# A change to a kernel

A Trainium2 kernel in raw Bass. Each change is traced through the code before it is run; then its result is given, and at the end why.

## The inputs

From the reference program:

~~~python
kernel_name = 'mk_conv_seq_d2_conv_nchw512_3912d8'
~~~

The reference program's inputs, by name, type and shape:

~~~text
x: float32 [8, 512, 32, 32]
L0_conv_Wq: float32 [512, 512]
L0_conv_bq: float32 [512]
L0_conv_Wk: float32 [512, 512]
L0_conv_bk: float32 [512]
L0_conv_Wv: float32 [512, 512]
L0_conv_bv: float32 [512]
L0_conv_Wo: float32 [512, 512]
L0_conv_bo: float32 [512]
L0_conv_Wsp: float32 [8, 512]
L0_conv_bsp: float32 [8]
L0_conv_Wse1: float32 [32, 512]
L0_conv_bse1: float32 [32]
L0_conv_Wse2: float32 [512, 32]
L0_conv_bse2: float32 [512]
L0_conv_gamma: float32 [512]
L0_conv_beta: float32 [512]
L1_conv_PE: float32 [32, 32, 32]
L1_conv_Wq: float32 [256, 512]
L1_conv_bq: float32 [256]
L1_conv_Wk: float32 [256, 512]
L1_conv_bk: float32 [256]
L1_conv_Wv: float32 [512, 512]
L1_conv_bv: float32 [512]
L1_conv_W1: float32 [512, 512]
L1_conv_b1: float32 [512]
L1_conv_W2: float32 [512, 512]
L1_conv_b2: float32 [512]
~~~

## The kernel

This version passes the check below. Parts that the changes do not touch are left out, as marked.

~~~python
from contextlib import ExitStack
import concourse.bass as bass
from concourse import mybir
F32 = mybir.dt.float32
F32R = mybir.dt.float32r
ALU = mybir.AluOpType
ACT = mybir.ActivationFunctionType
AX_X = mybir.AxisListType.X
P = 128
B, C, H, W = 8, 512, 32, 32
N = H * W
HALF = 512
NH = N // HALF
CC = C // P
HEADS = 8
PAIRS = HEADS // 2
D = C // HEADS
NT = N // P
TILES = 2 * NT
GT = TILES // NH
SE = C // 16
# ... lines 22 to 30 left out
FIRST = 0
# ... lines 32 to 39 left out
def layer0(nc, x, w_qkv, w_out, vec, w_sp, b_sp, w_se1, b_se1, w_se2, ident_d, mask_d, y):
    with ExitStack() as ctx:
# ... lines 42 to 45 left out
        def sem(name):
            return ctx.enter_context(nc.semaphore(name))
# ... lines 48 to 51 left out
        vecs = sb("vecs0", [P, len(V0) * CC])
        eps = sb("eps", [P, 1])
        bias = sb("bias", [P, 2])
        wsp = sb("wsp", [P, CC, HEADS])
        bsp = sb("bsp", [HEADS, 2])
        wse1 = sb("wse1", [P, CC, SE])
# ... lines 58 to 62 left out
        xf = sb("xf", [P, CC, N])
# ... lines 64 to 77 left out
        full = sb("full", [P, HALF])
        high = [sb(f"qk_high{o}", [P, N], F32R) for o in range(2)]
        low = [sb(f"qk_low{o}", [P, N], F32R) for o in range(2)]
        q1 = [sb(f"q1_{j}", [P, N], F32R) for j in range(2)]
        k1 = [sb(f"k1_{j}", [P, N], F32R) for j in range(2)]
        qk2 = sb("qk2", [D + 4, 2, 2, N], F32R)
        q2, k2 = ([qk2[:, o, j, :] for j in range(2)] for o in range(2))
        vt = sb("vt0", [P, NT, P])
        prob = sb("prob", [P, 2, N])
        pt = sb("pt", [P, 2, NT, HALF])
        nmax = sb("nmax0", [P, TILES])
        zsum = sb("zsum0", [P, TILES])
        zinv = sb("zinv0", [P, TILES])
        zdiag = sb("zdiag", [P, 2, HALF])
        zrow = sb("zrow", [P, HALF])
        ps_s = [ps(f"ps_s{i}", [P, N]) for i in range(2)]
# ... lines 94 to 101 stand in the diff
        x_in = sem("x_in")
        wqk_in, wv_in = sem("wqk_in"), sem("wv_in")
        mask_out = sem("mask_out")
        mask_in = sem("mask_in")
        q_in, k_in = sem("q_in"), sem("k_in")
        y_out = sem("y_out")
        sp_ps = sem("sp_ps")
        sp_e = sem("sp_e")
        mask_ok = sem("mask_ok")
        pool_ok = sem("pool_ok")
        se1_ps, hid_ok, se2_ps, sez_ok, see_ok = (sem(n) for n in ("se1_ps", "hid_ok", "se2_ps", "sez_ok", "see_ok"))
        cw_ok = sem("cw_ok")
        xf_ok = sem("xf_ok")
        qk_ps = sem("qk_ps")
        full_ok = sem("full_ok")
# ... lines 117 to 120 left out
        v_ok = sem("v_ok")
# ... lines 122 to 129 left out
        zrow_ok = sem("zrow_ok")
# ... lines 131 to 145 left out
        def vec_at(name, c):
            return vecs[:, V0[name] + c:V0[name] + c + 1]
        def halves(t, g):
            return t[:, g * HALF:(g + 1) * HALF]
        QK_AT = {i: [] for i in range(TILES)}
        for n in range(4 * CC):
            QK_AT[1 + n // 2 if n < 4 else n - 1 if n != 8 else n].append((n // CC, n % CC))
        ENDS = {i: n for i in range(TILES) for n, c in QK_AT[i] if c == CC - 1}
        SP_AT = (1, 2)
        POOL_AT = range(CC)
        SQUEEZE_AT, EXCITE_AT, GATE_AT = 10, 11, 12
        PARTS = NH * CC
        PART_AT = (3, 4, 5, 8, 9, 10, 11, 12)
        PSUM_QK = (1, 1, 0, 0)
# ... lines 160 to 168 stand in the diff
                    sp.dma_start(wqk[:], w_qkv[pair, :, :, 0:2 * P].rearrange("o p c n -> (o p) c n")).then_inc(wqk_in, 16)
                def load_v(pair):
                    sp.dma_start(wv[:], w_qkv[pair, :, :, 2 * P:].rearrange("o p c n -> (o p) c n")).then_inc(wv_in, 16)
                load_qk(slice(0, 1))
                load_v(slice(0, 1))
                sp.dma_start(ident[:], ident_d).then_inc(ident_in, 16)
                sp.dma_start(wo[:], w_out).then_inc(wo_in, 16)
                sp.wait_ge(const_ok, 1)
                def gates(k, nxt):
                    sp.wait_ge(mask_ok, k + 1)
                    sp.dma_start(mask_d[:, 1:4, :], mrow[:]).then_inc(mask_out, 16)
                    sp.dma_start(mask_d[:, 0:1, :], mrow[:, 0:1, :]).then_inc(mask_out, 16)
# ... lines 181 to 187 stand in the diff
                        sp.wait_ge(s_ps, k * TILES)
                    sp.wait_ge(low_ok, k * 4 + 2)
                    for j in range(2):
                        own = slice(D * j, D * j + D)
# ... lines 192 to 197 stand in the diff
                    sp.wait_ge(low_ok, k * 4 + 4)
                    for j in range(2):
                        own = slice(D * j, D * j + D)
                        sp.dma_start(k1[j][0:D, :].bitcast(F32), high[1][own, :].bitcast(F32)).then_inc(k_in, 16)
# ... lines 202 to 216 stand in the diff
                                     yt[:, c, :]).then_inc(y_out, 16)
                sp.wait_ge(y_out, B * CC * 16 + 1)
                sp.wait_ge(x_in, (B + 1 + CC) * 16)
                sp.wait_ge(wqk_in, (B * PAIRS + 2) * 16)
                sp.wait_ge(wv_in, (B * PAIRS + 1) * 16)
                sp.wait_ge(mask_in, (B * PAIRS + 1) * MASK_COPIES)
                sp.wait_ge(q_in, (B * PAIRS + 1) * COPIES)
                sp.wait_ge(k_in, (B * PAIRS + 1) * COPIES)
            @block.tensor
            def _(pe):
                def spatial(k, g):
                    if g:
                        pe.wait_ge(sp_e, k * 2 + 1)
                    elif k is not FIRST:
                        pe.wait_ge(v_ok, (k * PAIRS) * 2)
                    if k is not FIRST:
                        pe.wait_ge(x_in, (k + CC) * 16)
                    for c in range(CC):
                        if k is FIRST:
                            pe.wait_ge(x_in, (c + 1) * 16)
                        mm = pe.matmul(ps_p[0:HEADS, :], wsp[:, c, :], halves(xraw[:, c, :], g),
                                       start=c == 0, stop=c == CC - 1)
                    mm.then_inc(sp_ps, 1)
                def squeeze(k):
                    pe.wait_ge(pool_ok, (k + 1) * CC)
                    for c in range(CC):
                        mm = pe.matmul(ps_o[0:SE, 0:1], wse1[:, c, :], pooled[:, c:c + 1],
                                       start=c == 0, stop=c == CC - 1)
                    mm.then_inc(se1_ps, 1)
                def excite(k):
                    pe.wait_ge(hid_ok, k + 1)
                    for c in range(CC):
                        mm = pe.matmul(ps_o[:, 1 + c:2 + c], wse2[:, c * P:(c + 1) * P], hid[:],
                                       start=True, stop=True)
                    mm.then_inc(se2_ps, 1)
                def quarter(k, n, c, dst):
                    if n == 0 and c == 0:
                        pe.wait_ge(wqk_in, (k + 1) * 16)
                    mm = pe.matmul(dst, wqk[:, c, n // NH * P:(n // NH + 1) * P], halves(xf[:, c, :], n % NH),
                                   start=c == 0, stop=c == CC - 1)
                    if c == CC - 1:
                        mm.then_inc(qk_ps, 1)
                def queries_keys(k, n):
                    for c in range(CC):
                        quarter(k, n, c, halves(ps_s[PSUM_QK[n]], n % NH))
# ... lines 262 to 274 stand in the diff
                        j, t = i % 2, i // 2
                        if i >= 2:
                            pe.wait_ge(exp_ok, it * TILES + i - 1)
                        for g in range(NH):
                            pe.matmul(halves(ps_s[j], g), q1[j][:, t * P:(t + 1) * P], halves(k1[j], g),
                                      start=True, stop=False)
                            mm = pe.matmul(halves(ps_s[j], g), q2[j][:, t * P:(t + 1) * P], halves(k2[j], g),
                                           start=False, stop=True)
                        mm.then_inc(s_ps, 1)
                    def turn(i):
                        pe.wait_ge(exp_ok, it * TILES + i + 1)
                        for h, copied in ((0, pt_a), (1, pt_d)):
                            if i:
                                pe.wait_ge(copied, it * TILES + i)
# ... lines 289 to 292 left out
                    def weigh(g):
                        end = GT * g + GT - 1
                        pe.wait_ge(pt_a, it * TILES + end + 1)
                        pe.wait_ge(pt_d, it * TILES + end + 1)
                        if g:
                            pe.wait_ge(at_ok, it * NH + g)
                            if last:
                                pe.wait_ge(sez_ok, b + 2)
                        else:
                            pe.wait_ge(v_ok, it * 2 + 2)
                        for m in range(NT):
                            for j in range(2):
                                own = slice(D * j, D * j + D)
                                pe.matmul(ps_o[own, :], vt[:, m, own], pt[:, j, m, :],
                                          start=m == 0, stop=m == NT - 1)
                        pe.wait_ge(diag_ok, it * TILES + end + 1)
                        if last:
                            pe.wait_ge(part_ok, b * PARTS + (PARTS if g else 3))
                        else:
                            pe.wait_ge(full_ok, (it + 1) * 4 + 2 * g + 2)
                        for j in range(2):
                            mm = pe.matmul(ps_p[D * j:D * j + D, :], ones[:], zdiag[:, j, :], start=True, stop=True)
                        mm.then_inc(o_ps, 1)
                    def part(n):
                        if n == 0:
                            pe.wait_ge(wo_in, 16)
                            pe.wait_ge(at_ok, it * NH)
                            pe.wait_ge(sp_e, b * 2 + 4)
                        elif PART_AT[n - 1] < GT <= PART_AT[n]:
                            pe.wait_ge(zrow_ok, it * NH + 2)
                        else:
                            pe.wait_ge(part_ok, b * PARTS + n)
                        for c in range(CC - 1):
                            mm = pe.matmul(ps_p[:], wo[:, c, n // NH * P:(n // NH + 1) * P],
# ... lines 327 to 335 stand in the diff
                                part(PART_AT.index(i))
                            if i == SQUEEZE_AT:
                                pe.wait_ge(at_ok, it * NH + 1)
                                squeeze(b + 1)
                            if i == EXCITE_AT:
                                excite(b + 1)
                        else:
                            for n, c in QK_AT[i]:
                                if c == 0 and n == 0:
                                    pe.wait_ge(v_ok, it * 2 + 2)
                                elif c == 0 and n == 2:
                                    pe.wait_ge(zrow_ok, it * NH + 2)
# ... lines 348 to 359 stand in the diff
                        turn(i)
                        filler(i)
                        if i == GT - 1:
# ... lines 363 to 373 stand in the diff
                for n in range(4):
                    queries_keys(0, n)
                pe.wait_ge(ident_in, 16)
                with pe.Fori(0, B) as b:
                    with pe.Fori(0, PAIRS - 1) as p:
                        attend(pe.snap(b * PAIRS + p), False)
                    it = pe.snap(b * PAIRS + PAIRS - 1)
                    attend(it, True)
                    for g in range(NH):
                        if g:
                            pe.wait_ge(at_ok, (b + 1) * NH * PAIRS)
                        for o in range(CC - 1):
# ... lines 386 to 390 left out
                    for g in range(NH):
# ... lines 392 to 399 left out
                    for g in range(NH):
# ... lines 401 to 415 left out
            def _(act):
                def spatial(k, g):
                    act.wait_ge(sp_ps, k * 2 + g + 1)
                    act.activation(halves(gate, g), ps_p[0:HEADS, :], ACT.Exp, bias=bsp[:, 1:2],
# ... lines 420 to 427 left out
                def gated(k, c):
                    if c == 0:
                        act.wait_ge(cw_ok, k + 1)
                    if k is not FIRST:
                        act.wait_ge(part_ok, (k - 1) * PARTS + NH * (c + 1))
                    act.activation(xf[:, c, :], xraw[:, c, :], ACT.Identity, scale=cw[:, c:c + 1]).then_inc(xf_ok, 1)
                def biases(p):
                    act.activation(bias[:, 0:1], vecs[:, bass.ds(p + V0["bq"], 1)], ACT.Identity, scale=SCALE0)
                    act.activation(bias[:, 1:2], vecs[:, bass.ds(p + V0["bk"], 1)], ACT.Identity).then_inc(bias_ok, 1)
                def quarter(k, n, src):
                    if n == 0:
                        act.wait_ge(bias_ok, k + 1)
                    act.wait_ge(qk_ps, k * 4 + n + 1)
                    if n or k is not FIRST:
                        act.wait_ge(low_ok, k * 4 + n)
                    if n < NH:
                        ins = act.activation(full[:], src, ACT.Identity, bias=bias[:, 0:1], scale=SCALE0)
                    else:
                        ins = act.activation(full[:], src, ACT.Identity, bias=bias[:, 1:2])
                    ins.then_inc(full_ok, 1)
                def queries_keys(k, n):
                    quarter(k, n, halves(ps_s[PSUM_QK[n]], n % NH))
# ... lines 450 to 456 stand in the diff
                        if i >= 2:
                            act.wait_ge(t_ps, (it * TILES + i) * 2 - 2)
                        act.activation(prob[:, i % 2, :], ps_s[i % 2][:], ACT.Exp, bias=nmax[:, i:i + 1],
                                       accum_out=zsum[:, i:i + 1]).then_inc(exp_ok, 1)
                    def copy_t(i):
                        act.wait_ge(t_ps, (it * TILES + i) * 2 + 1)
                        q = i // 2 % 4
                        act.activation(pt[:, i % 2, 0:4, q * P:(q + 1) * P],
                                       ps_t[:, 0:HALF].rearrange("p (m n) -> p m n", m=4),
                                       ACT.Identity).then_inc(pt_a, 1)
                    def copy_z(g):
                        act.wait_ge(o_ps, it * NH + g + 2)
# ... lines 469 to 487 stand in the diff
                        elif last and i == SQUEEZE_AT:
                            squeeze(b + 1)
                        elif last and i == GATE_AT:
                            excite(b + 1)
# ... lines 492 to 498 stand in the diff
                squeeze(0)
                excite(0)
                act.sem_inc(y_out, 1)
                act.sem_inc(zrow_ok, 1)
                for c in range(CC):
                    gated(FIRST, c)
                biases(0)
                for n in range(4):
                    queries_keys(FIRST, n)
                with act.Fori(0, B) as b:
                    with act.Fori(0, PAIRS - 1) as p:
                        attend(act.snap(b * PAIRS + p), p, False)
                    it = act.snap(b * PAIRS + PAIRS - 1)
                    attend(it, None, True)
                    gated(b + 1, CC - 1)
                    for n in range(2):
                        queries_keys(it + 1, n)
                    for c in range(CC):
                        act.wait_ge(cen_ok, b * CC + c + 1)
                        act.activation(attn[:, c, :], yt[:, c, :], ACT.Square).then_inc(sq_ok, 1)
                        if c >= CC - 2:
                            queries_keys(it + 1, c)
                    act.wait_ge(var_ps, b + 1)
                    act.activation(std[:], ps_t[:, 0:NT], ACT.Sqrt, bias=eps[:]).then_inc(std_ok, 1)
                    act.wait_ge(rstd_ps, b + 1)
                    act.activation(total[:], ps_t[:], ACT.Identity).then_inc(rstd_ok, 1)
            @block.vector
# ... lines 526 to 532 stand in the diff
                    ins.then_inc(dchain, 1)
                    dve.wait_ge(dchain, k * STEPS + ch[0])
                def pool(k, c):
                    dve.wait_ge(x_in, c * 16 + 16 if k is FIRST else (k + CC) * 16)
                    dve.tensor_reduce(pooled[:, c:c + 1], xraw[:, c, :], AX_X, ALU.add).then_inc(pool_ok, 1)
                def excite(k):
                    dve.wait_ge(se2_ps, k + 1)
                    dve.tensor_tensor(sez[:], ps_o[:, 1:1 + CC], vecs[:, V0["bse2"]:V0["bse2"] + CC],
                                      ALU.add).then_inc(sez_ok, 1)
                    dve.wait_ge(see_ok, k + 1)
                    link(dve.tensor_scalar(sez[:], sez[:], 1.0, None, ALU.add), k)
                    dve.reciprocal(cw[:], sez[:]).then_inc(cw_ok, 1)
                def mask(k, steps):
                    for n in steps:
                        part = slice(n % 4 * N // 4, (n % 4 + 1) * N // 4)
                        if n < 4:
                            dve.wait_ge(sp_e, k * 2 + n // 2 + 1)
                            link(dve.tensor_scalar(gate[:, part], gate[:, part], 1.0, None, ALU.add), k)
                            last = dve.reciprocal(gate[:, part], gate[:, part])
                        elif n == 4:
# ... lines 553 to 560 left out
                        elif n == 5:
# ... lines 562 to 584 left out
                def split(k, n):
                    own = (n // NH, n % NH)
                    dve.wait_ge(full_ok, k * 4 + n + 1)
# ... lines 588 to 591 left out
                def part(b, n):
                    o, g = n // NH, n % NH
# ... lines 594 to 596 left out
                    dve.scalar_tensor_tensor(halves(yt[:, o, :], g), ps_p[:], vec_at("bo", o), halves(xf[:, o, :], g),
# ... lines 598 to 603 left out
                def attend(it, p, last):
                    def maxima(i):
                        dve.wait_ge(s_ps, it * TILES + i + 1)
                        dve.tensor_reduce(nmax[:, i:i + 1], ps_s[i % 2][:], AX_X, ALU.max,
                                          negate=True).then_inc(max_ok, 1)
                    def copy_t(i):
                        q = i // 2 % 4
                        dve.wait_ge(t_ps, (it * TILES + i) * 2 + 2)
                        dve.tensor_copy(pt[:, i % 2, 4:8, q * P:(q + 1) * P],
                                        ps_t[:, HALF:N].rearrange("p (m n) -> p m n", m=4)).then_inc(pt_d, 1)
                        dve.reciprocal(zinv[:, i:i + 1], zsum[:, i:i + 1]).then_inc(zinv_ok, 1)
                    def place(g):
                        dve.wait_ge(zrow_ok, it * NH + g + 2)
                        dst = attn[:, bass.ds(p, 1), g * HALF:(g + 1) * HALF].rearrange("p o n -> p (o n)")
                        dve.tensor_tensor(dst, ps_o[:], zrow[:], ALU.mult).then_inc(mul_ok, 1)
                        dve.wait_ge(mul_ok, it * NH + g + 1)
                        dve.tensor_scalar(dst, dst, vecs[:, bass.ds(p + V0["bv"], 1)], None,
# ... lines 621 to 623 left out
                    for i in range(TILES):
                        if i < TILES - 2:
                            maxima(i + 2)
                        copy_t(i)
                        if i == GT:
                            place(0)
                        if last and i in POOL_AT:
                            pool(b + 1, i)
                        if last and i == GATE_AT:
                            excite(b + 1)
                        if not last and i - 1 in ENDS:
                            split(it + 1, ENDS[i - 1])
                        if last and i in PART_AT:
                            part(b, PART_AT.index(i))
                        if last and i in MASK_AT:
                            mask(b + 1, MASK_AT[i])
                    place(1)
                dve.memset(mean_w[:], 1.0 / C)
                dve.memset(ones[:], 1.0)
# ... lines 643 to 649 stand in the diff
                excite(0)
                for steps, n in ((range(4), 0), ((4, 5), 1), ((6, 7, 8), 2), ((), 3)):
                    mask(0, steps)
                    split(0, n)
                with dve.Fori(0, B) as b:
                    with dve.Fori(0, PAIRS - 1) as p:
                        attend(dve.snap(b * PAIRS + p), p, False)
                    it = dve.snap(b * PAIRS + PAIRS - 1)
                    ch[0] = 0
                    attend(it, PAIRS - 1, True)
                    assert ch[0] == STEPS, ch[0]
                    for c in range(CC):
                        dve.wait_ge(wo_ps, b * CC + c + 1)
                        dve.wait_ge(part_ok, b * PARTS + NH * (c + 1))
# ... lines 664 to 668 left out
                        split(it + 1, n)
                    dve.wait_ge(mean_ps, b + 1)
                    for c in range(CC):
                        dve.tensor_tensor(yt[:, c, :], yt[:, c, :], ps_t[:], ALU.subtract).then_inc(cen_ok, 1)
                    split(it + 1, 2)
                    dve.wait_ge(sq_ok, b * CC + 2)
                    add_up(b * SUMS + CC - 1, attn, 1)
                    split(it + 1, 3)
                    for c in range(2, CC):
                        dve.wait_ge(sq_ok, b * CC + c + 1)
                        add_up(b * SUMS + CC - 1, attn, c)
                    dve.wait_ge(std_ok, b + 1)
                    dve.reciprocal(istd[:], std[:]).then_inc(istd_ok, 1)
# ... lines 682 to 688 stand in the diff
                        for i in range(TILES):
                            if i % GT == 0:
                                pool.wait_ge(o_ps, it * NH + i // GT + 1)
                            pool.wait_ge(zinv_ok, it * TILES + i + 1)
                            q = i // 2 % 4
                            pool.tensor_tensor(zdiag[:, i % 2, q * P:(q + 1) * P], ident[:],
                                               zinv[:, i:i + 1].broadcast_to([P, P]), ALU.mult).then_inc(diag_ok, 1)
                    for c in range(CC):
                        pool.wait_ge(sq_ok, b * CC + c + 1)
                        pool.tensor_tensor(yt[:, c, :], yt[:, c, :], vec_at("gamma", c).broadcast_to([P, N]),
                                           ALU.mult).then_inc(gamma_ok, 1)
                    pool.wait_ge(rstd_ok, b + 1)
                    for c in range(CC):
# ... lines 702 to 706 left out
def layer1(nc, y, w_qkv, w1_d, w2_d, vec, bv_d, pe_d, out):
    with ExitStack() as ctx:
# ... lines 709 to 712 left out
        def sem(name):
            return ctx.enter_context(nc.semaphore(name))
        w1 = sb("w1", [P, CC, C])
        w2 = sb("w2", [P, CC, C])
        vecs = sb("vecs1", [P, len(V1) * CC])
# ... lines 718 to 726 left out
        vt = [sb(f"vt1_{u}", [P, NT, P]) for u in range(2)]
# ... lines 728 to 734 left out
        nmax = sb("nmax1", [P, TILES])
        nms = sb("nms", [P, TILES])
        zsum = sb("zsum1", [P, TILES])
        zinv = sb("zinv1", [P, TILES])
        ps_s = [ps(f"ps1_s{i}", [P, N]) for i in range(2)]
        ps_o = ps("ps1_o", [P, N])
        ps_p = ps("ps1_p", [P, N])
        const_in = sem("const1_in")
        mlp_in = sem("mlp_in")
        x_in = sem("x1_in")
# ... lines 745 to 750 left out
        full_ok, high_ok, low_ok = sem("full1_ok"), sem("high1_ok"), sem("low1_ok")
        v_ok = sem("v1_ok")
# ... lines 753 to 759 left out
        at_ok = sem("at1_ok")
        part_ps = sem("part1_ps")
        part_ok = sem("part1_ok")
        h_ps = sem("h_ps")
        z01_ok, z23_ok, zc_ok, e_ok, num_ok, ln_ok, inv_ok = (
            sem(n) for n in ("z01_ok", "z23_ok", "zc_ok", "e_ok", "num_ok", "ln_ok", "inv1_ok"))
        mish_ok = sem("mish_ok")
        r_ps = sem("r_ps")
        res_ok = sem("res1_ok")
        zn_ok = sem("zn_ok")
        newton_ok = sem("newton_ok")
        MOVES = 16 * 16
# ... lines 772 to 778 stand in the diff
            @block.sync
            def _(sp):
                sp.dma_start(wpair[0][:], w_qkv[0]).then_inc(w_in[0], 16)
                sp.dma_start(xin[:], y[0]).then_inc(x_in, 16)
                for dst, src in ((vecs, vec), (pos, pe_d)):
                    sp.dma_start(dst[:], src).then_inc(const_in, 16)
                sp.dma_start(bv[:], bv_d.partition_broadcast(P)).then_inc(const_in, 16)
                sp.dma_start(wpair[1][:], w_qkv[1]).then_inc(w_in[1], 16)
                for dst, src in ((w1, w1_d), (w2, w2_d)):
                    sp.dma_start(dst[:], src).then_inc(mlp_in, 16)
                def operands(k, u):
                    for q_at, k_at, part, ready in (((0, 1), (0, 2), high, high_ok), ((2, 3), (1, 3), low, low_ok)):
                        sp.wait_ge(ready, k + 1)
                        for j in range(2):
                            for at in q_at:
                                sp.dma_start(qs[u][j][at * DQ:(at + 1) * DQ, :].bitcast(F32),
                                             part[DQ * j:DQ * j + DQ, :].bitcast(F32)).then_inc(op_in, 16)
                            for at in k_at:
                                sp.dma_start(ks[u][j][at * DQ:(at + 1) * DQ, :].bitcast(F32),
                                             part[QS1 + DQ * j:QS1 + DQ * j + DQ, :].bitcast(F32)).then_inc(op_in, 16)
# ... lines 799 to 801 left out
                operands(0, 0)
                sp.sem_inc(out_done, 1)
                with sp.Fori(0, B) as b:
                    nxt = sp.snap((b + 1) % B)
                    for u in range(PAIRS):
                        it = sp.snap(b * PAIRS + u)
                        weights(it, u)
                        if u == 0:
                            sp.wait_ge(out_done, b * CC * 16 + 1)
                            sp.dma_start(res[:], y[bass.ds(b, 1)].rearrange("o p c n -> (o p) c n")).then_inc(r_in, 16)
                        if u == PAIRS - 1:
                            sp.dma_start(xin[:], y[bass.ds(nxt, 1)].rearrange("o p c n -> (o p) c n")).then_inc(x_in, 16)
                        operands(it + 1, (u + 1) % 2)
                    for c in range(CC):
                        sp.wait_ge(res_ok, b * CC + c + 3)
                        sp.dma_start(out[bass.ds(b, 1), c * P:(c + 1) * P, :].rearrange("o p n -> (o p) n"),
                                     res[:, c, :]).then_inc(out_done, 16)
                sp.wait_ge(out_done, B * CC * 16 + 1)
                sp.wait_ge(x_in, (B + 1) * 16)
# ... lines 821 to 824 left out
            def _(pe):
                def chunk_product(dst, w, src, done):
                    for g in range(NH):
                        for c in range(CC):
                            mm = pe.matmul(halves(dst, g), w(c), halves(src(c), g), start=c == 0, stop=c == CC - 1)
                    mm.then_inc(done, 1)
                def qk_quarter(k, u, n):
                    g = n // 2
                    for c in range(2 * (n % 2), 2 * (n % 2) + 2):
                        mm = pe.matmul(halves(ps_p, g), wpair[u % 2][:, c, 0:P], halves(xin[:, c, :], g),
# ... lines 835 to 837 left out
                def v_tiles(k, u, tiles):
                    for m in tiles:
                        for c in range(CC):
                            mm = pe.matmul(ps_p[:, m * P:(m + 1) * P], xin[:, c, m * P:(m + 1) * P],
                                           wpair[u % 2][:, c, P:2 * P], start=c == 0, stop=c == CC - 1)
                    if m == NT - 1:
                        mm.then_inc(v_ps, 1)
                def scores(it, u, t, first_of=None):
                    for j in range(2):
                        if first_of is not None:
                            pe.wait_ge(res_ok, first_of * CC + j + 1)
                        pe.wait_ge(exp_ok, it * TILES + 2 * t + j + 1)
                        for g in range(NH):
                            mm = pe.matmul(halves(ps_s[j], g), ks[u % 2][j][:, t * P:(t + 1) * P],
                                           halves(qs[u % 2][j], g), start=True, stop=True)
                        mm.then_inc(s_ps, 1)
                def weigh(it, t):
# ... lines 855 to 857 left out
                    for g in range(NH):
# ... lines 859 to 862 left out
                pe.wait_ge(x_in, 16)
# ... lines 864 to 866 left out
                pe.wait_ge(full_ok, 1)
                v_tiles(0, 0, range(V_MLP))
                with pe.Fori(0, B) as b:
                    def part(it, n):
                        if n == 0:
                            pe.wait_ge(mlp_in, 2 * 16)
                            pe.wait_ge(v_ok, it + 1)
                        elif n >= 2:
                            pe.wait_ge(part_ok, b * PARTS + n - 1)
                        for c in range(CC - 1):
                            mm = pe.matmul(halves(ps_p, n % 2), w1[:, c, n // 2 * P:(n // 2 + 1) * P],
                                           halves(attn[:, c, :], n % 2), start=c == 0, stop=c == CC - 2)
                        mm.then_inc(part_ps, 1)
                    for u in range(PAIRS):
                        it = pe.snap(b * PAIRS + u)
                        k, last = it + 1, u == PAIRS - 1
                        if u == 0:
                            pe.wait_ge(op_in, (it + 1) * MOVES)
                            scores(it, u, 0, first_of=b)
                            v_tiles(it, 0, range(V_MLP, NT))
                        for t in range(NT):
                            if t < NT - 1:
                                scores(it, u, t + 1)
                            elif not last:
# ... lines 891 to 896 left out
                            if 0 <= n < 4:
                                if n == 0:
                                    pe.wait_ge(v_ok, it + 1)
                                    pe.wait_ge(w_in[(u + 1) % 2], (b * 2 + (u + 1) // 2 + 1) * 16)
                                    if last:
                                        pe.wait_ge(x_in, (b + 2) * 16)
                                        pe.wait_ge(part_ok, (b + 1) * PARTS)
                                qk_quarter(k, u + 1, n)
                            elif not last and t < V_STEP + len(V_TILES):
                                if t == V_STEP:
                                    pe.wait_ge(full_ok, it + 2)
                                v_tiles(k, u + 1, V_TILES[t - V_STEP])
                    pe.wait_ge(at_ok, (b + 1) * PAIRS + 1)
                    for o in range(2):
                        for g in range(NH):
                            mm = pe.matmul(halves(ps_s[o], g), w1[:, CC - 1, o * P:(o + 1) * P],
                                           halves(attn[:, CC - 1, :], g), start=True, stop=True)
                        mm.then_inc(h_ps, 1)
                    for o in range(2, CC):
                        pe.wait_ge(z01_ok, b * 2 + o - 1)
# ... lines 917 to 925 stand in the diff
                                pe.wait_ge(z23_ok, b * 2 + o + 1)
                            for g in range(NH):
                                mm = pe.matmul(halves(ps_s[o], g), w2[:, c, o * P:(o + 1) * P], halves(hid[:, c, :], g),
                                               start=c == 0, stop=c == CC - 1)
                            if c == CC - 1:
                                mm.then_inc(r_ps, 1)
                    for o in range(2, CC):
                        pe.wait_ge(res_ok, b * CC + o + 1)
                        chunk_product(ps_s[o % 2], lambda c: w2[:, c, o * P:(o + 1) * P],
                                      lambda c: hid[:, c, :], r_ps)
            @block.scalar
            def _(act):
                act.sem_inc(exp_ok, 2)
                act.sem_inc(at_ok, 1)
                act.wait_ge(const_in, 3 * 16)
                def exps(it, t):
                    for j in range(2):
                        i = 2 * t + j
                        act.wait_ge(nms_ok, it * TILES + i + 1)
                        act.wait_ge(o_ps, it * NT + t + 1)
                        act.activation(prob[:, t % 2, j, :], ps_s[j][:], ACT.Exp, bias=nms[:, i:i + 1],
                                       scale=SCALE1, accum_out=zsum[:, i:i + 1]).then_inc(exp_ok, 1)
                def qk_high(k):
                    act.wait_ge(full_ok, k + 1)
                    if k is not FIRST:
                        act.wait_ge(op_in, k * MOVES)
                    act.activation(high[:], full[:], ACT.Identity).then_inc(high_ok, 1)
                def part(b, n):
                    act.wait_ge(part_ps, b * PARTS + n + 1)
                    o = n // 2
                    act.activation(halves(hid[:, o, :], n % 2), halves(ps_p, n % 2), ACT.Identity,
                                   bias=vecs[:, V1["b1"] + o:V1["b1"] + o + 1]).then_inc(part_ok, 1)
                qk_high(FIRST)
                with act.Fori(0, B) as b:
                    exps(act.snap(b * PAIRS), 0)
                    for u in range(PAIRS):
                        it = act.snap(b * PAIRS + u)
# ... lines 963 to 973 left out
                    def hidden(c):
                        act.wait_ge(h_ps, b * CC + c + 1)
                        act.activation(hid[:, c, :], ps_s[c % 2][:], ACT.Identity,
                                       bias=vecs[:, V1["b1"] + c:V1["b1"] + c + 1]).then_inc(z23_ok, 1)
# ... lines 978 to 992 left out
            def _(dve):
# ... lines 994 to 996 left out
                dve.wait_ge(const_in, 3 * 16)
                def qk_full(k, u):
                    dve.wait_ge(qk_ps, k + 1)
                    dve.scalar_tensor_tensor(full[:], ps_p[:], vecs[:, V1["bqk"] + u:V1["bqk"] + u + 1],
                                             pos[:], ALU.add, ALU.add).then_inc(full_ok, 1)
# ... lines 1002 to 1004 left out
                def pair_values(k, u):
                    dve.wait_ge(v_ps, k + 1)
                    dve.tensor_tensor(vt[u % 2][:], ps_p[:].rearrange("p (m n) -> p m n", m=NT),
                                      bv[:, u * P:(u + 1) * P].rearrange("p (o n) -> p o n", o=1)
                                      .broadcast_to([P, NT, P]), ALU.add).then_inc(v_ok, 1)
                def maxima(it, t):
                    for j in range(2):
                        i = 2 * t + j
                        dve.wait_ge(s_ps, it * TILES + i + 1)
                        dve.tensor_reduce(nmax[:, i:i + 1], ps_s[j][:], AX_X, ALU.max,
                                          negate=True).then_inc(max_ok, 1)
                        dve.wait_ge(max_ok, it * TILES + i + 1)
                        dve.tensor_scalar(nms[:, i:i + 1], nmax[:, i:i + 1], SCALE1, None,
                                          ALU.mult).then_inc(nms_ok, 1)
                def scaled(it, u, t):
                    dve.wait_ge(exp_ok, it * TILES + 2 * t + 4)
# ... lines 1021 to 1023 left out
                    for j in range(2):
                        last = dve.tensor_scalar(vs[:, t % 2, j, :], vt[u % 2][:, t, D * j:D * j + D],
# ... lines 1026 to 1029 left out
                with dve.Fori(0, B) as b:
                    first_pair = dve.snap(b * PAIRS)
                    maxima(first_pair, 0)
                    pair_values(first_pair, 0)
                    for u in range(PAIRS):
                        it = dve.snap(b * PAIRS + u)
                        last = u == PAIRS - 1
                        for t in range(NT):
# ... lines 1038 to 1042 left out
                            elif not last:
# ... lines 1044 to 1048 left out
                    def bounded(c):
                        if c < 2:
                            dve.wait_ge(h_ps, b * CC + c + 1)
                            dve.wait_ge(part_ok, b * PARTS + NH * (c + 1))
                            dve.tensor_tensor(hid[:, c, :], ps_s[c][:], hid[:, c, :], ALU.add).then_inc(z01_ok, 1)
# ... lines 1054 to 1090 left out
                    for c in range(CC):
                        dve.wait_ge(r_ps, b * CC + c + 1)
                        dve.scalar_tensor_tensor(res[:, c, :], ps_s[c % 2][:], vecs[:, V1["b2"] + c:V1["b2"] + c + 1],
                                                 res[:, c, :], ALU.add, ALU.add).then_inc(res_ok, 1)
def build(nc, x, w0_qkv, w0_out, vec0, w_sp, b_sp, w_se1, b_se1, w_se2, ident, w1_qkv, w1, w2, vec1, bv1, pos, out):
    mask_d = nc.dram_tensor("mask_rows", (HEADS, 4, N), F32, kind="Internal").ap()
    y = nc.dram_tensor("layer0_out", (B, P, CC, N), F32, kind="Internal").ap()
    layer0(nc, x, w0_qkv, w0_out, vec0, w_sp, b_sp, w_se1, b_se1, w_se2, ident, mask_d, y)
    layer1(nc, y, w1_qkv, w1, w2, vec1, bv1, pos, out)
def kernel(**inputs):
# ... lines 1101 to 1109 left out
    l0 = {k: arr(f"L0_conv_{k}") for k in ("Wq", "Wk", "Wv", "Wo", "Wsp", "Wse1", "Wse2", "bq", "bk", "bv", "bo",
                                            "bsp", "bse1", "bse2", "gamma", "beta")}
# ... lines 1112 to 1116 left out
    given = {
# ... lines 1118 to 1121 left out
        "w_sp": turned(l0["Wsp"]),
        "b_sp": np.ascontiguousarray(l0["bsp"].reshape(HEADS, 1)),
        "w_se1": turned(l0["Wse1"]),
# ... lines 1125 to 1140 left out
~~~

## The check

Each version is built for the chip and then run in the instruction-level simulator with its race detector on. The run must end, and the outputs must be finite and agree with the reference within bounds. A version can fail by a data race, a semaphore race, a deadlock, NaN or inf, wrong values, a read of memory that it has not written, or a refusal by the build. The simulator fills memory that was never written with NaN and refuses most reads of bytes that still belong to an earlier tile.

## Change 1, to the kernel above

~~~diff
--- before.py
+++ after.py
@@ -94,8 +94,10 @@
         ps_t = ps("ps_t", [P, N])
         ps_o = ps("ps_o", [P, HALF])
         ps_p = ps("ps_p", [P, HALF])
+        v_dst = (ps_s[1][:, 0:HALF], ps_p[:])
         wo_dst = (ps_s[0], ps_s[1], ps_t, ps_s[0])
         const_in = sem("const_in")
+        wsp_in = sem("wsp_in")
         ident_in = sem("ident_in")
         wo_in = sem("wo_in")
         const_ok = sem("const_ok")
@@ -160,9 +162,10 @@
         with nc.Block() as block:
             @block.sync
             def _(sp):
+                sp.dma_start(wsp[:], w_sp).then_inc(wsp_in, 16)
                 for c in range(CC):
                     sp.dma_start(xraw[:, c, :], x[0, :, c, :]).then_inc(x_in, 16)
-                for dst, src in ((wsp[:], w_sp), (bsp[:, 0:1], b_sp), (vecs[:], vec), (wse1[:], w_se1),
+                for dst, src in ((bsp[:, 0:1], b_sp), (vecs[:], vec), (wse1[:], w_se1),
                                  (bse1[:], b_se1), (wse2[:], w_se2)):
                     sp.dma_start(dst, src).then_inc(const_in, 16)
                 def load_qk(pair):
@@ -181,7 +184,7 @@
                     sp.wait_ge(xf_ok, (k + 1) * CC)
                     sp.dma_start(xraw[:], x[nxt].rearrange("o p c n -> (o p) c n")).then_inc(x_in, 16)
                     sp.wait_ge(mask_out, (k + 1) * 32)
-                def operands(k, p, own_pair, nxt):
+                def query_operands(k, own_pair):
                     if k is not FIRST:
                         sp.wait_ge(v_ps, k * 2)
                         load_v(own_pair)
@@ -192,6 +195,7 @@
                         sp.dma_start(q1[j][0:D, :].bitcast(F32), high[0][own, :].bitcast(F32)).then_inc(q_in, 16)
                         sp.dma_start(q1[j][D:P, :].bitcast(F32), low[0][own, :].bitcast(F32)).then_inc(q_in, 16)
                         sp.dma_start(q2[j][0:D, :].bitcast(F32), high[0][own, :].bitcast(F32)).then_inc(q_in, 16)
+                def key_operands(k, p, nxt):
                     both = mask_d[bass.ds(p * 2, 2)].rearrange("j r n -> r j n")
                     sp.dma_start(qk2[D:D + 2, 0, :, :].bitcast(F32), both[2:4]).then_inc(mask_in, 16)
                     sp.dma_start(qk2[D:D + 4, 1, :, :].bitcast(F32), both).then_inc(mask_in, 16)
@@ -202,15 +206,20 @@
                         sp.dma_start(k1[j][D:P, :].bitcast(F32), high[1][own, :].bitcast(F32)).then_inc(k_in, 16)
                         sp.dma_start(k2[j][0:D, :].bitcast(F32), low[1][own, :].bitcast(F32)).then_inc(k_in, 16)
                     load_qk(nxt)
+                query_operands(FIRST, None)
                 gates(0, slice(1, 2))
-                operands(0, 0, None, slice(1, 2))
+                key_operands(FIRST, 0, slice(1, 2))
                 with sp.Fori(0, B) as b:
                     ahead = sp.snap((b + 2) % B)
                     with sp.Fori(0, PAIRS - 1) as p:
                         nxt = sp.snap((p + 2) % PAIRS)
-                        operands(sp.snap(b * PAIRS + p + 1), p + 1, bass.ds(p + 1, 1), bass.ds(nxt, 1))
+                        k = sp.snap(b * PAIRS + p + 1)
+                        query_operands(k, bass.ds(p + 1, 1))
+                        key_operands(k, p + 1, bass.ds(nxt, 1))
                     gates(sp.snap(b + 1), bass.ds(ahead, 1))
-                    operands(sp.snap(b * PAIRS + PAIRS), 0, slice(0, 1), slice(1, 2))
+                    k = sp.snap(b * PAIRS + PAIRS)
+                    query_operands(k, slice(0, 1))
+                    key_operands(k, 0, slice(1, 2))
                     for c in range(CC):
                         sp.wait_ge(res_ok, b * CC + c + 1)
                         sp.dma_start(y[bass.ds(b, 1), :, c, :].rearrange("o p n -> (o p) n"),
@@ -262,13 +271,14 @@
                 def attend(it, last):
                     def values(g):
                         if g:
-                            pe.wait_ge(v_ok, it * 2 + 1)
+                            pe.wait_ge(zrow_ok, it * NH + 1)
                         else:
                             pe.wait_ge(wv_in, (it + 1) * 16)
-                            pe.wait_ge(zrow_ok, it * NH + 1)
+                            pe.wait_ge(full_ok, (it + 1) * 4)
                         for m in range(4):
                             for c in range(CC):
-                                mm = pe.matmul(ps_p[:, m * P:(m + 1) * P], xf[:, c, (4 * g + m) * P:(4 * g + m + 1) * P],
+                                mm = pe.matmul(v_dst[g][:, m * P:(m + 1) * P],
+                                               xf[:, c, (4 * g + m) * P:(4 * g + m + 1) * P],
                                                wv[:, c, :], start=c == 0, stop=c == CC - 1)
                         mm.then_inc(v_ps, 1)
                     def scores(i):
@@ -327,9 +337,7 @@
                                            halves(attn[:, c, :], n % NH), start=c == 0, stop=c == CC - 2)
                         mm.then_inc(part_ps, 1)
                     def filler(i):
-                        if i == 0:
-                            values(1)
-                        elif last:
+                        if last:
                             if i in SP_AT:
                                 spatial(b + 1, SP_AT.index(i))
                             if i in PART_AT:
@@ -348,12 +356,14 @@
                                 elif c == 0:
                                     pe.wait_ge(full_ok, (it + 1) * 4 + n)
                                 quarter(it + 1, n, c, ps_p[:])
+                    values(0)
                     pe.wait_ge(q_in, (it + 1) * COPIES)
                     pe.wait_ge(mask_in, (it + 1) * MASK_COPIES)
                     pe.wait_ge(k_in, (it + 1) * COPIES)
                     scores(0)
+                    pe.wait_ge(v_ok, it * 2 + 1)
                     scores(1)
-                    values(0)
+                    values(1)
                     for i in range(TILES):
                         if i < TILES - 2 and i != GT:
                             scores(i + 2)
@@ -363,11 +373,12 @@
                             scores(i + 3)
                             weigh(0)
                     weigh(1)
-                pe.wait_ge(const_in, 6 * 16)
-                pe.wait_ge(const_ok, 1)
+                pe.wait_ge(wsp_in, 16)
                 pe.sem_inc(o_ps, 1)
                 for g in range(NH):
                     spatial(FIRST, g)
+                pe.wait_ge(const_in, 5 * 16)
+                pe.wait_ge(const_ok, 1)
                 squeeze(0)
                 excite(0)
                 pe.wait_ge(xf_ok, CC)
@@ -450,7 +461,7 @@
                 def attend(it, p, last):
                     def values(g):
                         act.wait_ge(v_ps, it * 2 + g + 1)
-                        act.activation(vt[:, 4 * g:4 * g + 4, :], ps_p[:].rearrange("p (m n) -> p m n", m=4),
+                        act.activation(vt[:, 4 * g:4 * g + 4, :], v_dst[g].rearrange("p (m n) -> p m n", m=4),
                                        ACT.Identity).then_inc(v_ok, 1)
                     def exps(i):
                         act.wait_ge(max_ok, it * TILES + i + 1)
@@ -469,19 +480,18 @@
                         if g:
                             act.wait_ge(mul_ok, it * NH + g)
                         act.activation(zrow[:], ps_p[:], ACT.Identity).then_inc(zrow_ok, 1)
+                    values(0)
                     exps(0)
                     biases(0 if last else p + 1)
                     for i in range(TILES):
                         if i < TILES - 1:
                             exps(i + 1)
                         if i == 0:
-                            values(0)
+                            values(1)
                         if i == GT:
                             copy_z(0)
                         copy_t(i)
-                        if i == 0:
-                            values(1)
-                        elif not last and i in ENDS:
+                        if not last and i in ENDS:
                             quarter(it + 1, ENDS[i], ps_p[:])
                         elif last and i in SP_AT:
                             spatial(b + 1, SP_AT.index(i))
@@ -492,7 +502,7 @@
                         elif last and i > GATE_AT:
                             gated(b + 1, i - GATE_AT - 1)
                     copy_z(1)
-                act.wait_ge(const_in, 6 * 16)
+                act.wait_ge(const_in, 5 * 16)
                 act.wait_ge(const_ok, 1)
                 for g in range(NH):
                     spatial(0, g)
@@ -526,7 +536,7 @@
             def _(dve):
                 ch = [0]
                 MASK_STEPS = 9
-                MASK_AT = {2: (0,), 4: (1,), 5: (2,), 6: (3,), 9: (4,), 10: (5,), 11: (6,), 13: (7,), 14: (8,)}
+                MASK_AT = {2: (0,), GT - 1: (1, 2, 3), 9: (4,), 10: (5,), TILES - 1: (6, 7, 8)}
                 STEPS = 1 + 4 * 2 + 2 + 3 + 2
                 def link(ins, k):
                     ch[0] += 1
@@ -643,7 +653,7 @@
                 dve.memset(eps[:], LN_EPS)
                 for j in range(2):
                     dve.memset(q2[j][D:D + 4, :].bitcast(F32), 1.0)
-                dve.wait_ge(const_in, 6 * 16)
+                dve.wait_ge(const_in, 5 * 16)
                 dve.tensor_scalar(bsp[:, 1:2], bsp[:, 0:1], -1.0, None, ALU.mult).then_inc(const_ok, 1)
                 for c in range(CC):
                     pool(FIRST, c)
@@ -682,7 +692,7 @@
             @block.gpsimd
             def _(pool):
                 pool.wait_ge(ident_in, 16)
-                pool.wait_ge(const_in, 6 * 16)
+                pool.wait_ge(const_in, 5 * 16)
                 with pool.Fori(0, B) as b:
                     with pool.Fori(0, PAIRS) as p:
                         it = pool.snap(b * PAIRS + p)
@@ -772,7 +782,8 @@
         QK_STEP, V_STEP = 0, 4
         V_TILES = ([0, 1, 2], [3, 4, 5], [6, 7])
         PARTS = 2 * NH
-        V_MLP = 5
+        V_BEFORE = {0: range(0, 4), 2: range(4, 7)}
+        V_MLP = 7
         def halves(t, g):
             return t[:, g * HALF:(g + 1) * HALF]
         with nc.Block() as block:
@@ -917,9 +928,10 @@
                         chunk_product(ps_s[o % 2], lambda c: w1[:, c, o * P:(o + 1) * P],
                                       lambda c: attn[:, c, :], h_ps)
                     for c in range(CC):
-                        if c == 2:
+                        if c == 0:
                             pe.wait_ge(full_ok, (b + 1) * PAIRS + 1)
-                            v_tiles(0, 0, range(V_MLP))
+                        if c in V_BEFORE:
+                            v_tiles(0, 0, V_BEFORE[c])
                         pe.wait_ge(mish_ok, b * CC + c + 1)
                         for o in range(2):
                             if c == 0:
~~~

### Trace

1. The hunks in order.
 - a: layer0 setup adds `v_dst = (ps_s[1][:, 0:HALF], ps_p[:])` and semaphore `wsp_in`.
 - b: SP loads `wsp` first, on `wsp_in`; `const_in` keeps five loads.
 - c, d, e: `operands` becomes `query_operands` and `key_operands`; on the first trip the query half precedes `gates(0, ...)`.
 - f: PE `values` writes `v_dst[g]` with new waits (`full_ok` for g=0, `zrow_ok` for g=1).
 - g, h: `filler(0)` no longer issues `values(1)`. `values(0)` leads `attend`, `scores(1)` is guarded by `v_ok`, and `values(1)` follows.
 - i: PE prologue waits `wsp_in`, runs `spatial`, then waits `const_in` 80 and `const_ok`.
 - j, k: ACT `values` reads `v_dst[g]`; `values(0)` leads, and `values(1)` follows `exps(1)`.
 - l, n, o: `const_in` thresholds fall to `5 * 16` on ACT, DVE and Pool.
 - m: `MASK_AT` is regrouped.
 - p, q: in layer1, `V_MLP` goes 5 to 7, and `V_BEFORE` places tiles 0-3 before c=0 and tiles 4-6 before c=2.

2. Constants. The five remaining loads are bsp, vecs, wse1, bse1 and wse2, giving 80, which matches `5 * 16` on four engines. `wsp` is read only by PE `spatial`, which follows `pe.wait_ge(wsp_in, 16)`. ACT's `spatial` reads `bsp[:, 1:2]` after `const_ok`. PE's `squeeze(0)` reads `wse1` after the 80. `ones` is used later, behind `const_ok`. Closed.

3. PE `spatial(FIRST, 0)` now runs while x loads may still be in flight: `pe.wait_ge(x_in, (c + 1) * 16)` on a semaphore shared by four DMAs. The Trainium skill's DMA page warns that two in-flight DMAs sharing a semaphore can satisfy a partial threshold early, and that one queue does not order completion. Is this a new failure? The wait lines themselves are old, and `const_in` never counted the x loads, so the old PE wait gave no stated order between them either; DVE's `pool(FIRST, c)` uses the same partial thresholds. What changed is timing: formerly PE reached them only after six later loads on that queue had completed. A detector that judges by semaphore relations meets the same relations as before; one that judges by actual arrival meets a tighter case. On the chip the hazard is real under the page's rule. It remains a risk rather than a certain failure.

4. Prologue cycle check. `spatial(FIRST, 1)` waits `sp_e` 1, from ACT after its constants and `const_ok`. DVE makes `const_ok` after `const_in`, and SP issues all of those loads before any wait on PE. `o_ps` gets its seed 1 earlier; Pool still needs `zinv_ok` before writing `zdiag`. No cycle.

5. SP split. `query_operands(FIRST, None)` waits `low_ok` 2. DVE reaches `split(0, 1)` after mask steps 0-5, and those printed need only `sp_e`. ACT's quarters need `qk_ps`, `bias_ok` and `low_ok`. Nothing printed there needs `gates(0)`. It writes q1 whole and q2 rows 0:D, while the mask copies go to rows D onward. `key_operands` still comes after the `mask_out` wait inside `gates`. In the loop the two halves run back to back, in the old order. The argument order `(k, p, nxt)` matches all three calls. Closed.

6. `values(0)` into ps_s[1], bank 0. Who last touched it?
 - it=0: `queries_keys` n=0,1 used ps_s[1]. `full_ok` 4 means ACT has read all four quarters.
 - it=1: PE's previous `turn(15)` waited `exp_ok` 16, so `exps(15)` has read ps_s[1]; `exps(15)` itself followed `max_ok`, so DVE's `maxima(15)` is done.
 - it=4, after a batch: `wo_dst[1]` is ps_s[1], but queries n=0,1 of k=4 were written over it later (their PE waits are in lines left out). `full_ok` 20 then covers ACT's reads.
 The address is one 2 KiB bank, and four accumulation groups run one after another in disjoint columns. Each `start` clears bits, not finished data. Closed for order and shape.

7. Can `full_ok` (it+1)*4 hang? In a middle attend, QK_AT ends quarters at i=2, 6, 10, 14, so ACT finishes n=3 at i=14 of the preceding attend. It waits `low_ok` for split 2, which DVE issues at i=11. At a batch end the four `queries_keys` precede the next ACT attend. `wv_in` (it+1)*16 comes from `query_operands(it)`, which waits `v_ps` it*2 and, at a batch end, the preceding `gates`: `mask_ok` and `xf_ok`, both produced by the old attend or just after it. None needs the new `values(0)`. Closed.

8. Handing ps_s[1] back. ACT `values(0)` waits `v_ps` it*2+1, writes vt tiles 0-3 and raises `v_ok` to it*2+1. PE holds `scores(1)` on exactly that. The old vt contents were read by `weigh(1)`, whose `o_ps` the preceding `copy_z(1)` waited on. ACT's `exps(0)` follows, needing only `scores(0)`, which PE issues with no wait on it. No cycle.

9. `values(1)` into ps_p waits `zrow_ok` it*2+1: seed 1 for it=0, 3 for it=1, the preceding `copy_z(1)`. ACT reads it after `exps(1)`, which needs `scores(1)`, issued earlier. The next ps_p writers wait: quarter n=0 at i=1 on `v_ok` it*2+2, and the last pair's `spatial(b+1, 0)` on (b+1)*8, equal to it*2+2 for it=4b+3. QK_AT[0] is empty, and neither SP_AT nor PART_AT holds 0, so dropping the i==0 branch loses nothing. `weigh(0)` waits `v_ok` it*2+2 for all of vt.

10. xf and wv lifetime. `full_ok` implies the projections have used every xf chunk of this batch. The last pair's `gated(b+1, c)` is far behind ACT's `v_ps` wait. `load_v` waits `v_ps` k*2, both halves. Closed.

11. Mask steps are now 2:(0), 7:(1,2,3), 9:(4), 10:(5), 15:(6,7,8): nine, once each and in order. `link` counts statically; steps 6 now follow `excite` at 12, but the total is the same, so `ch[0] == STEPS` holds. The bodies of steps 4-8 are left out. The prologue already runs groups (0-3), (4,5) and (6,7,8), and dchain thresholds of k=1 need k=0 to have added exactly STEPS, so per-step linking does not depend on grouping. `mask_ok` comes at i=15, before `place(1)`; its printed consumer is SP `gates`. PE's attend in progress does not need it.

12. Layer1. Prologue tiles 0-6 are followed by `range(7, 8)`, which raises `v_ps`. In the loop V_BEFORE covers 0-3 (bank 0) and 4-6 (bank 1), total 7. Moving the `full_ok` wait from c=2 to c=0 could hang only if PE signalled something between; the c loop increments only `r_ps` at c=CC-1. ps_p at that point: `part_ok` (b+1)*PARTS was waited before `qk_quarter`, and `full_ok` covers DVE's read of it. xin and wpair[0] were waited for at n==0. Tile 7's `start` leaves tiles 4-6 data intact. Closed.

13. Weighing. The riskiest new access is `values(0)` into ps_s[1], closed on one side by `pe.wait_ge(full_ok, (it + 1) * 4)` and on the other by `pe.wait_ge(v_ok, it * 2 + 1)`. The residual doubt is the earlier meeting of partial `x_in` thresholds in step 3, with lines the passing kernel already held. No certain fault was found, so a pass is the forecast.

Verdict before the run: it passes the check (chance of passing: 80 in 100).

### Result

The version failed with a semaphore race.

~~~text
SemaphoreRace: PE (I-260) waits for semaphore $105 x_in >= 16, which can be met by SP (I-53) (incremented it to 16) and also by SP (I-56) (incremented it to 64): on hardware the wait may pass after either.
~~~

## Trying a fix

Step 3 of the trace found this fault. PE (I-260) is the `c == 0` wait in `spatial(FIRST, g)`, x_in >= 16; SP's first x load (I-53, to 16) and fourth (I-56, to 64) are unordered. Counting all four loads cures it; `pool` has the same partial thresholds.

~~~diff
--- before.py
+++ after.py
@@ -239,9 +239,6 @@
                     elif k is not FIRST:
                         pe.wait_ge(v_ok, (k * PAIRS) * 2)
-                    if k is not FIRST:
-                        pe.wait_ge(x_in, (k + CC) * 16)
-                    for c in range(CC):
-                        if k is FIRST:
-                            pe.wait_ge(x_in, (c + 1) * 16)
+                    pe.wait_ge(x_in, (k + CC) * 16)
+                    for c in range(CC):
                         mm = pe.matmul(ps_p[0:HEADS, :], wsp[:, c, :], halves(xraw[:, c, :], g),
                                        start=c == 0, stop=c == CC - 1)
@@ -544,5 +541,5 @@
                     dve.wait_ge(dchain, k * STEPS + ch[0])
                 def pool(k, c):
-                    dve.wait_ge(x_in, c * 16 + 16 if k is FIRST else (k + CC) * 16)
+                    dve.wait_ge(x_in, (k + CC) * 16)
                     dve.tensor_reduce(pooled[:, c:c + 1], xraw[:, c, :], AX_X, ALU.add).then_inc(pool_ok, 1)
                 def excite(k):
~~~

With `FIRST = 0`, both waits ask for 64, so every load issued so far is counted. The next x load follows `mask_ok` and `xf_ok`, which depend on PE's `spatial` and DVE's `pool`, so it cannot meet these waits. SP issues all four loads without waiting, so no cycle appears. The remaining risk is a second fault hidden behind the first, perhaps in the moved `values` calls or the regrouped mask steps, whose bodies are partly left out. Chance of passing: 84 in 100.

The patched version passed the check.

The run confirms that counting all four loads removes the race. It does not test the `pool` hunk alone, so its need is unproven, since DVE's `const_in` wait already precedes it. The patch cures the fault and keeps `spatial` ahead of the constants, but gives up overlapping the first chunks' matmuls with the remaining x loads. That `mask_ok` depends on `spatial` rests partly on left-out mask steps; the patched version was not run on a chip.

## Why change 1 failed

A partial count on a semaphore that several DMAs in flight share does not tell which load landed. The rule comes from the message, and the Trainium skill's DMA page supports it. Before the change, `pe.wait_ge(const_in, 6 * 16)` and `const_ok`, behind six loads issued after x, likely kept PE's partial waits clear of loads in flight. A chip would be exposed to stale `xraw` reads by that page's rule; not run.

The trace in hindsight. Step 3 found the place and the right rule, and then called it "a risk rather than a certain failure"; step 13 set it aside as "lines the passing kernel already held". Step 3 left open whether the detector judges by semaphore relations or by arrival, and the forecast of a pass leaned, unchecked, on its meeting the same case as before. Its remark that the relations are the same was false: the waits on `const_in` and `const_ok` ahead of `spatial` were themselves semaphore relations, and hunk i moved them behind it. Its remark that the old PE wait "gave no stated order" was false too: the Trainium skill's DMA page says that a semaphore increment lands only after every earlier write from its DMA engine, so a full count of later loads that use all the engines of the x loads also covers the x loads. Step 3 stated the timing change and did not carry it into the verdict. Step 2 closed the constants correctly by full counts, but did not ask what else the old `const_in` wait delayed. The patched version passed, so the check found no second fault behind this one.

To carry over. When a wait is moved or dropped ahead of partial-count waits on a semaphore shared by several DMAs, check whether those DMAs can now still be in flight together. If they can, wait for the count of all of them or give each its own semaphore; a smaller count is safe where the increments that it leaves out are ordered after the wait or after the increments that it counts.
